# A change to a kernel

A Trainium2 kernel in raw Bass. Each change is traced through the code before it is run; then its result is given, and at the end why.

## The inputs

From the reference program:

~~~python
kernel_name = 'mk_adaln_attn_ffn_d2_seqx_r8_88fc5b'
~~~

The reference program's inputs, by name, type and shape:

~~~text
x: float32 [32, 32, 128]
itok_B_0_8: int32 [32]
itok_B_2_61: int32 [32]
itok_B_0_2: int32 [32]
L0_cond_W1: float32 [10, 128, 32]
L0_cond_b1: float32 [10, 32]
L0_cond_W2: float32 [10, 32, 128]
L0_cond_b2: float32 [10, 128]
L0_cond_gamma: float32 [10, 128]
L0_cond_beta: float32 [10, 128]
L0_attn_Wq: float32 [128, 128]
L0_attn_bq: float32 [128]
L0_attn_Wk: float32 [128, 128]
L0_attn_bk: float32 [128]
L0_attn_Wv: float32 [128, 128]
L0_attn_bv: float32 [128]
L0_attn_Wo: float32 [128, 128]
L0_attn_bo: float32 [128]
L0_cond2_weight: float32 [64, 128, 128]
L0_cond2_bias: float32 [64, 128]
L0_ffn_W1: float32 [128, 512]
L0_ffn_b1: float32 [512]
L0_ffn_A1: float32 [3, 128, 8]
L0_ffn_B1: float32 [3, 8, 512]
L0_ffn_R1: float32 [128, 3]
L0_ffn_W2: float32 [512, 128]
L0_ffn_b2: float32 [128]
L0_ffn_A2: float32 [3, 512, 8]
L0_ffn_B2: float32 [3, 8, 128]
L0_ffn_R2: float32 [512, 3]
L1_cond_expert_wi: float32 [4, 128, 512]
L1_cond_expert_wo: float32 [4, 512, 128]
L1_cond_share_wi: float32 [3, 128, 512]
L1_cond_share_wo: float32 [3, 512, 128]
L1_cond_gate_vecs: float32 [3, 4]
L1_cond_gate_w1: float32 [512, 128]
L1_cond_gate_w2: float32 [128, 4]
L1_attn_Wq: float32 [8, 128, 128]
L1_attn_bq: float32 [8, 128]
L1_attn_Wk: float32 [8, 128, 128]
L1_attn_bk: float32 [8, 128]
L1_attn_Wv: float32 [8, 128, 128]
L1_attn_bv: float32 [8, 128]
L1_attn_Wo: float32 [8, 128, 128]
L1_attn_bo: float32 [8, 128]
L1_attn_ln1_s: float32 [8, 128]
L1_attn_ln1_b: float32 [8, 128]
L1_attn_W1: float32 [8, 128, 512]
L1_attn_b1: float32 [8, 512]
L1_attn_W2: float32 [8, 512, 128]
L1_attn_b2: float32 [8, 128]
L1_attn_ln2_s: float32 [8, 128]
L1_attn_ln2_b: float32 [8, 128]
L1_cond2_wi: float32 [5, 128, 512]
L1_cond2_wo: float32 [5, 512, 128]
L1_cond2_swi: float32 [2, 128, 512]
L1_cond2_swo: float32 [2, 512, 128]
L1_cond2_g1: float32 [384, 128]
L1_cond2_g2: float32 [128, 3]
L1_ffn_q_node_w: float32 [15, 128]
L1_ffn_q_node_b: float32 [15]
L1_ffn_q_w1: float32 [16, 128, 64]
L1_ffn_q_b1: float32 [16, 64]
L1_ffn_q_w2: float32 [16, 64, 128]
L1_ffn_q_b2: float32 [16, 128]
L1_ffn_k_node_w: float32 [15, 128]
L1_ffn_k_node_b: float32 [15]
L1_ffn_k_w1: float32 [16, 128, 64]
L1_ffn_k_b1: float32 [16, 64]
L1_ffn_k_w2: float32 [16, 64, 128]
L1_ffn_k_b2: float32 [16, 128]
L1_ffn_v_node_w: float32 [15, 128]
L1_ffn_v_node_b: float32 [15]
L1_ffn_v_w1: float32 [16, 128, 64]
L1_ffn_v_b1: float32 [16, 64]
L1_ffn_v_w2: float32 [16, 64, 128]
L1_ffn_v_b2: float32 [16, 128]
~~~

## The kernel

This version passes the check below. Parts that the changes do not touch are left out, as marked.

~~~python
from contextlib import ExitStack
import numpy as np
import concourse.bass as bass
from concourse import mybir
F32 = mybir.dt.float32
BF16 = mybir.dt.bfloat16
F32R = mybir.dt.float32r
I32 = mybir.dt.int32
ALU = mybir.AluOpType
ACT = mybir.ActivationFunctionType
AX_X = mybir.AxisListType.X
P = 128
B, S, D = 32, 32, 128
HALVES = (0, 1)
HB = B // 2
HT = HB * S
TILES = HT // P
# ... lines 18 to 20 left out
HEADS, HD = 16, 8
QUAD = 32
HPQ = QUAD // HD
HG = HEADS // HPQ
# ... lines 25 to 27 left out
FF = 512
FC = FF // P
ME, MR = 3, 8
MER = ME * MR
L1E, L1S = 4, 3
TYPES = 3
L2S = 2
LAYERS = 8
TREES, LEAVES, LEAFW = 3, 16, 64
# ... lines 37 to 43 left out
R_LEAF = LV * LAYERS
R_ADAPT = 0
# ... lines 46 to 51 left out
K_IDENT, K_ROPEQ, K_ROPEK, K_VMASK = 32, 32 + P, 32 + 2 * P, 32 + 3 * P
# ... lines 53 to 83 left out
    def step(self, ins):
        ins.then_inc(self.sem, 1)
        self.n += 1
    def sync(self):
        self.eng.wait_ge(self.sem, self.n if self.base is None else self.base + self.n)
    def link(self, ins):
        self.step(ins)
        self.sync()
# ... lines 92 to 98 left out
def network(nc, I, konst, out):
    ctx = ExitStack()
    with ctx:
        def sb(name, shape, dt=F32):
            return ctx.enter_context(nc.sbuf_tensor(name, shape, dt))
        kc = sb("kc", [P, K_END])
        ident, rope_q, rope_k = (kc[:, k:k + P] for k in (K_IDENT, K_ROPEQ, K_ROPEK))
# ... lines 106 to 113 left out
        minus_half = sb("minus_half", [P, TILES])
# ... lines 115 to 119 left out
        type_mask = sb("type_mask", [P, TYPES, B])
# ... lines 121 to 126 left out
        rope_bias = sb("rope_bias", [P, 2])
        key_bias = sb("key_bias", [P, HG])
        token_bias = sb("token_bias", [1, D])
# ... lines 130 to 137 stand in the diff
        gate1 = sb("gate1", [P, L1S + 1, D])
        gate2 = sb("gate2", [P, L1S + 1])
        gate1b = sb("gate1b", [P, L2S + 1, D])
        gate2b = sb("gate2b", [P, L2S + 1])
        gvec = sb("gvec", [TYPES, 3, L1E])
        gred = sb("gred", [TYPES, 4])
        type_coef = sb("type_coef", [P, L1E, B])
# ... lines 145 to 155 left out
        cf = sb("cf", [P, 2, HT])
# ... lines 157 to 160 left out
        rv = sb("rv", [P, 2, TILES])
        rstd = sb("rstd", [P, 2, TILES])
# ... lines 163 to 178 stand in the diff
        selt = sb("selt", [TREES * QUAD, 2, HT])
        selb = sb("selb", [TREES * QUAD, 2, HT], BF16)
        with ExitStack() as once:
# ... lines 182 to 187 left out
            arena = sb_once("arena", [P, NE1, 2, FF])
            Z = [sb_once(f"z{h}", [P, 16, HT]) for h in HALVES]
# ... lines 190 to 194 left out
        arena_r = sb("arena_r", [P, NE1, 2, FF], F32R)
        Z_R = []
# ... lines 197 to 202 stand in the diff
        row_parts = Z[1][0:1, 8:14, :].bitcast(BF16).rearrange("p a n -> p (a n)")
        gwide = Z[0][0:TYPES, 11, :].rearrange("p (e n) -> p e n", e=L1E)
        ps = [ctx.enter_context(nc.psum_tensor(f"ps{h}", [P, BANKS, HT], F32)) for h in HALVES]
# ... lines 206 to 209 left out
        S_ = Sems()
        names = """ld_rb p_rb p_own ld_const ld_ids ld_x ld_rows0 ld_rows ld_a1 ld_a ld_b ld_cat ld_c ld_d ld_gv ld_e ld_f0 ld_f1 ld_g ld_h st_out
            dve k_mem p_mm p_mmc p_keyb p_hot
# ... lines 213 to 223 stand in the diff
        block = ctx.enter_context(nc.Block())
        def w_tree(t):
            w = tree_v[:, :] if t == 2 else big[:, t * 2 * LFC * P:(t + 1) * 2 * LFC * P]
            return w.rearrange("p (a c n) -> p a c n", a=2, c=LFC)
        def tok(h, i):
            return slice(i * P, (i + 1) * P)
        def z(h, n, k=1):
            return Z[h][:, n, :] if k == 1 else Z[h][:, n:n + k, :]
        def by_batch(ap):
            return ap.rearrange("p (b s) -> p b s", s=S)
        def row_part(n):
            return row_parts[:, n * 2 * LAYERS * D:(n + 1) * 2 * LAYERS * D]
        def spread(ap, n):
            return ap.unsqueeze(len(ap.shape)).to_broadcast([*ap.shape, n])
# ... lines 238 to 241 left out
        def norm_count(l, h, n):
            first = isinstance(l, int) and l == 0
            last = isinstance(l, int) and l == LAYERS - 1
# ... lines 245 to 265 left out
        def _(sp):
            def load(dst, src, sem):
                sp.dma_start(dst, src).then_inc(S_[sem], 16)
            def row(name):
                return I[name].rearrange("(a n) -> a n", a=1)
# ... lines 271 to 304 left out
            sp.wait_ge(S_["p_rb"], 5)
            for part in range(3):
                load(bias3[part:part + 1, :, :].rearrange("p l d -> p (l d)"), row_part(part), "ld_rb")
            sp.wait_ge(S_["ld_ids"], 48)
# ... lines 309 to 313 left out
            load(gvec[:, 0, :], I["L1_cond_gate_vecs"], "ld_gv")
            for e in range(ME):
                load(ar1[:, e * MR:(e + 1) * MR], I["L0_ffn_A1"][e], "ld_d")
# ... lines 317 to 326 stand in the diff
                load(arena[:, at:at + n, 0, :], I[wi][0:n].rearrange("e d f -> d e f"), sem)
# ... lines 328 to 335 stand in the diff
                one = bass.ds(l, 1)
                for n, q in enumerate("qkvo"):
                    load(wl[s][:, n * D:(n + 1) * D].rearrange("p (a n) -> p a n", a=1),
# ... lines 339 to 347 left out
            sp.wait_ge(S_["ld_rb"], 16 * 5)
            sp.wait_ge(S_["p_mmc"], PREP["cols"])
# ... lines 350 to 353 left out
            sp.wait_ge(S_["dve"], 2)
# ... lines 355 to 358 left out
            sp.wait_ge(S_["c_mm"], 2)
            for t, q in enumerate("qkv"):
                load(w_tree(t)[:, 0].rearrange("p c (a n) -> p (c a) n", a=P // LEAFW),
# ... lines 362 to 369 stand in the diff
                    load_layer(it * 2 + (2 + s), s)
            for h in HALVES:
                sp.wait_ge(S_["h_fin"], h + 1)
                sp.dma_start(out.rearrange("b s d -> (b s) d").rearrange("(n p) d -> p n d", p=P)
                             [:, h * TILES:(h + 1) * TILES, :], yt[:, h]).then_inc(S_["st_out"], 16)
            sp.wait_ge(S_["st_out"], 32)
        @block.gpsimd
        def _(pool):
            nc.gpsimd.memset(filler[:, :], 0.0).then_inc(S_["k_mem"], 1)
            nc.gpsimd.memset(rows0[:, :], 0.0).then_inc(S_["k_mem"], 1)
# ... lines 380 to 389 stand in the diff
                                        ).then_inc(S_["rstd"], 1)
            for h in HALVES:
                root(h + 1, h)
            for n in range(2 * NG):
# ... lines 394 to 399 left out
                nc.gpsimd.tensor_copy(z(h, g % 3).rearrange("p (b j s) -> p b j s", b=GB, j=HPQ),
                                      src.unsqueeze(2).to_broadcast([P, GB, HPQ, S])).then_inc(S_["b_rep"], 1)
            own = Chain(pool, S_["p_own"])
            def split(whole, part, sem):
                own.link(nc.gpsimd.tensor_copy(part(0), whole))
                nc.gpsimd.tensor_tensor(part(1), whole, part(0), ALU.subtract).then_inc(S_[sem], 1)
            def split_weights(k, ffns):
                for f in ffns:
                    if f >= 2:
# ... lines 409 to 414 stand in the diff
                for h, m, n in ((1, l, 0), (0, l, 1), (0, l + 1, 0), (1, l, 1)):
                    root(norm_count(m, h, n) + 2, h)
# ... lines 417 to 421 left out
            last = LAYERS - 1
            for h, n in ((1, 0), (0, 1)):
                root(norm_count(last, h, n) + 2, h)
            pool.wait_ge(S_["ld_g"], 16 * (4 + L2S + TYPES))
# ... lines 426 to 431 left out
            for h in HALVES:
                pool.wait_ge(S_["g_out"], h + 1)
                split(cf[:, h], lambda part: (xn_r, xf_r)[part][:, h], "h_xl")
        @block.scalar
        def _(act):
            def copy(dst, src, sem):
                nc.scalar.activation(dst, src, ACT.Copy).then_inc(S_[sem], 1)
# ... lines 439 to 445 left out
            for c in range(LCH):
                m = min(P, LANGS * ADIM - c * P)
                for h in HALVES:
                    act.wait_ge(S_["a_hid"], 2 * c + h + 1)
                    nc.scalar.activation(z(h, c)[0:m, :], ps[h][0:m, c, :], ACT.Relu,
                                         bias=cols0[0:m, R_ADAPT + c:R_ADAPT + c + 1]).then_inc(S_["a_relu"], 1)
# ... lines 452 to 466 left out
            for n in range(2 * NG):
# ... lines 468 to 474 left out
                nc.scalar.activation(z(h, 4 + g), z(h, 4 + g), ACT.Exp).then_inc(S_["b_exp"], 1)
            for h in HALVES:
                act.wait_ge(S_["b_ctx"], h + 1)
                linear(z(h, 0), ps[h][:, 1, :], cols0[:, R_L0V:R_L0V + 1]).then_inc(S_["b_ctxc"], 1)
# ... lines 479 to 499 stand in the diff
            for h in HALVES:
# ... lines 501 to 528 stand in the diff
            def feature_maps(l, h, s):
                nc.scalar.preload_act_table_set("natural_log_exp_and_others")
                for bank, bias, dst, sem in ((2, V_BK, 6, "f_k"), (0, V_BQ, 4, "f_q")):
                    act.wait_ge(S_[sem], l * 2 + (h + 1))
                    nc.scalar.activation(z(h, dst), ps[h][:, bank, :], ACT.Exp, bias=col(bias, s)).then_inc(S_["f_exp"], 1)
# ... lines 534 to 536 left out
            def ratio(l, h):
# ... lines 538 to 541 left out
                nc.scalar.activation(z(h, 10), z(h, 10), ACT.Exp, scale=-1.0).then_inc(S_["f_ratio"], 1)
# ... lines 543 to 545 left out
            def affine(l, h, s):
                act.wait_ge(S_["f_tr"], norm_count(l, h, 0))
                linear(cf[:, h], ps[h][:, 1, :], col(V_B1, s), col(V_S1, s)).then_inc(S_["f_x"], 1)
            def gelu_h(l, h, s, chunks):
                for c in chunks:
                    act.wait_ge(S_["f_w1"], l * (2 * FC) + (h * FC + c + 1))
                    nc.scalar.activation(z(h, c), ps[h][:, FFN_BANK[c], :], ACT.Gelu_apprx_tanh,
                                         bias=col(V_FF + c, s)).then_inc(S_["f_h"], 1)
# ... lines 554 to 579 left out
            last = LAYERS - 1
            segment(last, 1, 1, last, 0, 1)
# ... lines 582 to 588 stand in the diff
            experts("g", L2S + TYPES, L2S)
            act.wait_ge(S_["p_mm"], PREP["node"])
            copy(node_t[:, :], ps[1][:, 1, 0:TREES * LEAVES], "p_mmc")
# ... lines 592 to 598 left out
            for n in range(TREES * LFC):
                t, c = divmod(n, LFC)
                for h in HALVES:
# ... lines 602 to 604 left out
                    nc.scalar.activation(z(h, 4 + n % 3), ps[h][:, n % 2, :], ACT.Relu,
                                         bias=cols[:, R_LEAF + n:R_LEAF + n + 1]).then_inc(S_["h_relu"], 1)
# ... lines 607 to 611 left out
            for h in HALVES:
                act.wait_ge(S_["h_sub"], h + 1)
                nc.scalar.activation(z(h, 3)[:, 0:HT // 4], z(h, 3)[:, 0:HT // 4], ACT.Exp,
                                     scale=float(1.0 / np.sqrt(D))).then_inc(S_["h_exp"], 1)
        @block.vector
        def _(dve):
# ... lines 618 to 647 left out
                V.tensor_scalar(rv[:, h, :], mv[:, h, :, 1], eps, None, ALU.add).then_inc(S_["var"], 1)
# ... lines 649 to 713 left out
            def residual(h, src, old, new, sem):
                V.tensor_tensor(new[:, h].rearrange("p i d -> p (i d)"), src, old[:, h].rearrange("p i d -> p (i d)"),
                                ALU.add).then_inc(S_[sem], 1)
            for h in HALVES:
                dve.wait_ge(S_["b_out"], h + 1)
                residual(h, ps[h][:, 2, :], xt[0], xt[1], "b_res")
            for h in HALVES:
# ... lines 721 to 733 stand in the diff
                    own.link(V.scalar_tensor_tensor(logit[:, h], logit[:, h], 1.0 / MR,
# ... lines 735 to 748 stand in the diff
                                            ALU.mult, ALU.mult))
            V.tensor_copy(gwide[:, :, :], spread(gvec[:, 2, :], P)).then_inc(S_["p_gw"], 1)
            mixture(1)
            for h in HALVES:
                dve.wait_ge(S_["d_out"], h + 1)
                residual(h, ps[h][:, 1, :], xt[1], xt[0], "d_res")
            def x_rest(k, copied, bank):
# ... lines 756 to 822 stand in the diff
                ksum, kv = small[:, h, 0:HB], small[:, h, HB:2 * HB]
                dve.wait_ge(S_["f_exp"], l * 4 + (2 * h + 1))
                own.link(V.tensor_scalar(z(h, 6), z(h, 6), 1.0, 1.0, ALU.min, ALU.subtract))
# ... lines 826 to 843 left out
            def values(l, h):
                dve.wait_ge(S_["f_ratio"], l * 2 + (h + 1))
                V.scalar_tensor_tensor(by_batch(z(h, 12)), by_batch(z(h, 10)), 1.0, spread(small2[:, h, 2 * HB:3 * HB], S),
                                       ALU.subtract, ALU.mult).then_inc(S_["f_u"], 1)
# ... lines 848 to 873 left out
            lead = own.n
# ... lines 875 to 882 left out
            last = LAYERS - 1
# ... lines 884 to 886 left out
            norm_scale(last, 1, 1)
            affine(last, 1, 1)
            for h in HALVES:
# ... lines 890 to 897 stand in the diff
                sc = ps[h][:, 0, 0:TILES * 64].rearrange("p (i k) -> p i k", i=TILES)[:, :, 0:TREES * LEAVES]
                d = dec[:, h]
                own.link(V.tensor_scalar(d.rearrange("p (i t) k -> p i (t k)", i=TILES), sc, 0.0, None, ALU.is_ge))
# ... lines 901 to 903 left out
                at, new, first = 0, 2, 1
                while first < NODES:
                    k = first + 1
                    src = r[:, :, at:at + k]
                    if 2 * k == LEAVES:
                        dst = sel[:, h].rearrange("p i t k -> p (i t) k")[:, :, 0:LEAVES]
                    else:
                        dst = r[:, :, new:new + 2 * k]
# ... lines 912 to 918 left out
                    at, new, first = new, new + 2 * k, first + k
            for h in HALVES:
                dve.wait_ge(S_["h_stc"], h + 1)
                V.tensor_copy(selb[:, h], selt[:, h]).then_inc(S_["h_stb"], 1)
            for n in range(TREES * LFC):
                t, c = divmod(n, LFC)
                for h in HALVES:
                    dve.wait_ge(S_["h_lbc"], 2 * t + h + 1)
                    dve.wait_ge(S_["h_relu"], 2 * n + h + 1)
                    V.scalar_tensor_tensor(z(h, 8 + n % 3), z(h, 12 + t), kc[:, K_LEAF + c:K_LEAF + c + 1], z(h, 4 + n % 3),
                                           ALU.is_equal, ALU.mult).then_inc(S_["h_mask"], 1)
# ... lines 930 to 954 left out
        def _(pe):
            T = nc.tensor
            def turn(dst, srcs, sem, n=P, m=P):
                for i, s in enumerate(srcs):
                    ins = T.transpose(dst[:, i * P:(i + 1) * P], s, ident)
                ins.then_inc(S_[sem], 1)
            def keep_warm(n, bank):
                for _ in range(n):
                    T.matmul(bank, filler[:, :].to_broadcast([P, P]), filler[:, :].to_broadcast([P, HT]), start=True, stop=True)
# ... lines 964 to 1038 left out
            def context(n):
# ... lines 1040 to 1042 left out
                for b in range(GB):
                    for q in range(HG):
                        r = slice(q * QUAD, (q + 1) * QUAD)
                        at = (b * HG + q) * S
# ... lines 1047 to 1058 left out
            for h in HALVES:
                pe.wait_ge(S_["b_ctxc"], h + 1)
                for i in range(TILES):
                    dst = ps[h][:, 2, tok(h, i)]
# ... lines 1063 to 1070 left out
            for h in HALVES:
                pe.wait_ge(S_["b_xf"], h + 1)
                for b in range(HB):
# ... lines 1074 to 1156 stand in the diff
                        pe.wait_ge(S_[k + "_w"], f + 1)
                    for h in HALVES:
                        if n == 0:
# ... lines 1160 to 1166 left out
                def output(n):
                    f, c = items[n]
# ... lines 1169 to 1178 stand in the diff
                        if c == FC - 1:
                            ins.then_inc(S_[k + "_acc"], 1)
# ... lines 1181 to 1201 stand in the diff
                turn(ps[h][:, 3, :], [cf[:, h][:, tok(h, i)] for i in range(TILES)], "f_ft")
            def project(l, h, s, n):
# ... lines 1204 to 1224 left out
            def ffn_in(l, h, s, chunks):
                for c in chunks:
                    if c == 3:
                        pe.wait_ge(S_["f_h"], l * (2 * FC) + (h * FC + 1))
# ... lines 1229 to 1283 left out
            last = LAYERS - 1
# ... lines 1285 to 1294 left out
            turns_back(last, 1, 1)
            for h in HALVES:
# ... lines 1297 to 1305 stand in the diff
            keep_warm(8, ps[0][:, 1, :])
            for h in HALVES:
                pe.wait_ge(S_["g_out"], h + 1)
                for i in range(TILES):
                    dst = ps[h][:, 0, i * 64:i * 64 + TREES * LEAVES]
# ... lines 1311 to 1338 left out
            def leaf_output(n):
                t, c = divmod(n, LFC)
                r = slice(t * QUAD, t * QUAD + LEAVES)
                for h in HALVES:
                    bank = ps[h][:, 2 + t % 2, :]
# ... lines 1344 to 1399 left out
~~~

## The check

Each version is built for the chip and then run in the instruction-level simulator with its race detector on. The run must end, and the outputs must be finite and agree with the reference within bounds. A version can fail by a data race, a semaphore race, a deadlock, NaN or inf, wrong values, a read of memory that it has not written, or a refusal by the build. The simulator fills memory that was never written with NaN and refuses most reads of bytes that still belong to an earlier tile.

## Change 1, to the kernel above

~~~diff
--- before.py
+++ after.py
@@ -130,8 +130,7 @@
         cat_bias = sb("cat_bias", [CATS, D])
         ar1 = sb("ar1", [P, MER + ME])
         ar2 = sb("ar2", [P, FC, MER + ME])
-        b1aug = sb("b1aug", [MER + 1, FF])
-        b2aug = sb("b2aug", [MER + 1, D])
+        lora_r = sb("lora_r", [3 * QUAD, FF + D], F32R)
         w1f = sb("w1f", [P, FF])
         w2f = sb("w2f", [P, FC, D])
         NE1 = L1S + L1E
@@ -163,16 +162,11 @@
         small = sb("small", [P, 2, 64])
         small2 = sb("small2", [P, 2, 64])
         logit = sb("logit", [P, 2, TILES, ME])
-        zg = sb("zg", [P, 2, TILES, QUAD])
-        zgt = sb("zgt", [QUAD, 2, HT])
-        gx = sb("gx", [P, B])
-        gh = sb("gh", [P, FC * B])
-        gy = sb("gy", [P, B])
-        grel = sb("grel", [P, B])
-        gate2w = sb("gate2w", [P, 4, P])
-        gsm = sb("gsm", [P, 3, B])
-        gexp = sb("gexp", [P, 4, B])
-        gcol = sb("gcol", [P, 4, B])
+        zgt = sb("zgt", [3 * QUAD, 2, HT], F32R)
+        gsm = sb("gsm", [HB, 2, 16])
+        gwb = sb("gwb", [HB, 2, 4, P])
+        gcol = sb("gcol", [P, 2, 4, HB])
+        grel = sb("grel", [P, 2, HB])
         dec = sb("dec", [P, 2, TILES * TREES, LEAVES])
         reach = sb("reach", [P, 2, TILES * TREES, 16])
         sel = sb("sel", [P, 2, TILES, TREES, QUAD])
@@ -197,6 +191,8 @@
         for h in HALVES:
             sb(f"z_low{h}", [P, 4, HT])
             Z_R.append(sb(f"zr{h}", [P, 12, HT], F32R))
+        lora = selt[:, :, :].rearrange("p h n -> p (h n)")[:, 0:FF + D]
+        zg = [Z[h][:, 10, 0:TILES * P].rearrange("p (i r k) -> p i r k", i=TILES, r=P // QUAD) for h in HALVES]
         lang_tok = Z[0][0:16, 14:16, :].rearrange("p a (b s) -> p (a b) s", s=S)
         w_nat = Z[1][:, 14, :].rearrange("p (n d) -> p n d", n=4)
         row_bias = Z[1][0:1, 4:8, :].rearrange("p a n -> p (a n)")
@@ -213,11 +209,11 @@
             p_gw
             x_tr x_f a_hid a_relu a_mask a_out a_tr a_cond var rstd xn
             b_qk b_k b_rep b_qe b_vr b_vx b_sc b_sub b_exp b_pt b_ctx b_ctxc b_out b_res b_tr b_xf
-            c_mm c_out d_r1 d_z d_e d_zt d_ztc d_hid d_relu d_r2 d_out d_res d_tr d_xf
-            e_xl e_w e_hid e_hi e_lo e_acc e_accc e_accd e_gx e_p1 e_p1c e_p2 e_p2c e_sum e_g1 e_g1c e_g2 e_gw e_gl e_ge e_out
+            c_mm c_out d_r1 d_z d_e d_zi d_w d_zt d_ztc d_zl d_hid d_relu d_r2 d_out d_res d_tr d_xf
+            e_xl e_w e_hid e_hi e_lo e_acc e_accc e_accd e_sum e_g1 e_g1c e_g2 e_ge e_gw e_gb e_gbc e_out
             f_q f_k f_v f_vb f_exp f_ln f_den f_ratio f_u f_o f_og f_tr f_x f_y f_ft f_w1 f_h f_w2 f_w2g
             g_res g_tr g_xf
-            g_xl g_w g_hid g_hi g_lo g_acc g_accc g_accd g_gx g_p1 g_p1c g_p2 g_p2c g_sum g_g1 g_g1c g_g2 g_gw g_gl g_ge g_out
+            g_xl g_w g_hid g_hi g_lo g_acc g_accc g_accd g_sum g_g1 g_g1c g_g2 g_ge g_gw g_gb g_gbc g_out
             h_w h_xl h_sc h_sel h_st h_stc h_stb h_lb h_lbc h_hid h_relu h_mask h_acc h_accc h_s h_sub h_exp h_pt h_o h_fin"""
         for n in names.split():
             S_[n]
@@ -317,10 +313,12 @@
                 load(ar2[:, :, e * MR:(e + 1) * MR], I["L0_ffn_A2"][e].rearrange("(c p) r -> p c r", p=P), "ld_d")
             load(ar1[:, MER:MER + ME], I["L0_ffn_R1"], "ld_d")
             load(ar2[:, :, MER:MER + ME], I["L0_ffn_R2"].rearrange("(c p) e -> p c e", p=P), "ld_d")
-            load(b1aug[0:MER, :], I["L0_ffn_B1"].rearrange("e r n -> (e r) n"), "ld_d")
-            load(b1aug[MER:MER + 1, :], row("L0_ffn_b1"), "ld_d")
-            load(b2aug[0:MER, :], I["L0_ffn_B2"].rearrange("e r n -> (e r) n"), "ld_d")
-            load(b2aug[MER:MER + 1, :], row("L0_ffn_b2"), "ld_d")
+            sp.wait_ge(S_["k_mem"], 7)
+            for r in range(0, 3 * QUAD, QUAD):
+                load(lora[r:r + MER, 0:FF], I["L0_ffn_B1"].rearrange("e r n -> (e r) n"), "ld_d")
+                load(lora[r + MER:r + MER + 1, 0:FF], row("L0_ffn_b1"), "ld_d")
+                load(lora[r:r + MER, FF:], I["L0_ffn_B2"].rearrange("e r n -> (e r) n"), "ld_d")
+                load(lora[r + MER:r + MER + 1, FF:], row("L0_ffn_b2"), "ld_d")
             load(w1f[:, :], I["L0_ffn_W1"], "ld_d")
             load(w2f[:, :, :], I["L0_ffn_W2"].rearrange("(c p) n -> p c n", p=P), "ld_d")
             def load_ffns(wi, wo, n, at, sem):
@@ -328,8 +326,8 @@
                 for e in range(n):
                     load(arena[:, at + e, 1, :].rearrange("p (c n) -> p c n", c=FC),
                          I[wo][e].rearrange("(c p) n -> p c n", p=P), sem)
-            load_ffns("L1_cond_expert_wi", "L1_cond_expert_wo", L1E, 0, "ld_e")
-            load_ffns("L1_cond_share_wi", "L1_cond_share_wo", L1S, L1E, "ld_e")
+            load_ffns("L1_cond_share_wi", "L1_cond_share_wo", L1S, 0, "ld_e")
+            load_ffns("L1_cond_expert_wi", "L1_cond_expert_wo", L1E, L1S, "ld_e")
             load(gate1[:, :, :], I["L1_cond_gate_w1"].rearrange("(c p) n -> p c n", p=P), "ld_e")
             load(gate2[:, :], I["L1_cond_gate_w2"], "ld_e")
             def load_layer(l, s):
@@ -362,8 +360,8 @@
                      I[f"L1_ffn_{q}_w1"].rearrange("l d n -> d l n"), "ld_h")
                 load(w_tree(t)[:, 1], I[f"L1_ffn_{q}_w2"].rearrange("(c a) n d -> (a n) c d", a=P // LEAFW), "ld_h")
             sp.wait_ge(S_["e_acc"], 2 * NE1)
-            load_ffns("L1_cond2_wi", "L1_cond2_wo", TYPES, 0, "ld_g")
-            load_ffns("L1_cond2_swi", "L1_cond2_swo", L2S, TYPES, "ld_g")
+            load_ffns("L1_cond2_swi", "L1_cond2_swo", L2S, 0, "ld_g")
+            load_ffns("L1_cond2_wi", "L1_cond2_wo", TYPES, L2S, "ld_g")
             with sp.Fori(0, LAYERS // 2 - 1) as it:
                 for s in range(2):
                     sp.wait_ge(S_["f_y"], it * 4 + (2 * s + 2))
@@ -380,10 +378,8 @@
             nc.gpsimd.memset(rows[:, :], 0.0).then_inc(S_["k_mem"], 1)
             nc.gpsimd.memset(ones[:, :], 1.0).then_inc(S_["k_mem"], 1)
             nc.gpsimd.memset(minus_half[:, :], -0.5).then_inc(S_["k_mem"], 1)
-            nc.gpsimd.memset(zg[:, :, :, :], 0.0).then_inc(S_["k_mem"], 1)
             nc.gpsimd.memset(ones3[:, :], 1.0).then_inc(S_["k_mem"], 1)
-            pool.wait_ge(S_["k_mem"], 7)
-            nc.gpsimd.memset(zg[:, :, :, MER:MER + 1], 1.0).then_inc(S_["k_mem"], 1)
+            nc.gpsimd.memset(lora[:, :], 0.0).then_inc(S_["k_mem"], 1)
             def root(n, half):
                 pool.wait_ge(S_["var"], n)
                 nc.gpsimd.tensor_tensor(rstd[:, half, :], rv[:, half, :], minus_half[:, :], ALU.pow
@@ -409,6 +405,13 @@
                         pool.wait_ge(S_[k + "_acc"], 2 * (f - 1))
                     split(arena[:, f].rearrange("p a n -> p (a n)"), lambda part: w_part(f, part), k + "_w")
             pool.wait_ge(S_["b_ctx"], 2)
+            for h in HALVES:
+                own.link(nc.gpsimd.memset(zg[h], 0.0))
+                nc.gpsimd.memset(zg[h][:, :, 0:3, MER:MER + 1], 1.0).then_inc(S_["d_zi"], 1)
+            pool.wait_ge(S_["ld_d"], 16 * (2 * ME + 16))
+            own.link(nc.gpsimd.tensor_copy(lora_r[:, :], lora[:, :]))
+            low = slice(2 * QUAD, 3 * QUAD)
+            nc.gpsimd.tensor_tensor(lora_r[low, :], lora[low, :], lora_r[low, :], ALU.subtract).then_inc(S_["d_w"], 1)
             pool.wait_ge(S_["ld_e"], 16 * (4 + L1S + L1E))
             split_weights("e", range(NE1))
             def layer(l):
@@ -479,21 +482,21 @@
             for h in HALVES:
                 act.wait_ge(S_["b_tr"], h + 1)
                 copy(xf[:, h], ps[h][:, 3, :], "b_xf")
-            def mixture(r):
-                for h in HALVES:
-                    act.wait_ge(S_["d_z"], 2 * (2 * r + h) + 1)
-                    nc.scalar.activation(logit[:, h], logit[:, h], ACT.Exp).then_inc(S_["d_e"], 1)
-                for h in HALVES:
-                    act.wait_ge(S_["d_zt"], 2 * r + h + 1)
-                    copy(zgt[:, h], ps[h][0:QUAD, 3, :], "d_ztc")
-            mixture(0)
             act.wait_ge(S_["p_gw"], 1)
             nc.scalar.activation(gvec[:, 1, :], gvec[:, 1, :], ACT.Exp, scale=10.0,
                                  accum_out=gred[:, 1:2]).then_inc(S_["p_gw"], 1)
-            for c in range(FC):
-                for h in HALVES:
-                    act.wait_ge(S_["d_hid"], 2 * c + h + 1)
-                    nc.scalar.activation(z(h, c), ps[h][:, c % 3, :], ACT.Relu).then_inc(S_["d_relu"], 1)
+            def mixture(r):
+                for h in HALVES:
+                    act.wait_ge(S_["d_z"], 4 * r + h + 1)
+                    nc.scalar.activation(logit[:, h], logit[:, h], ACT.Exp).then_inc(S_["d_e"], 1)
+                for h in HALVES:
+                    act.wait_ge(S_["d_zt"], 2 * r + h + 1)
+                    copy(zgt[:, h], ps[h][0:3 * QUAD, 3, :], "d_ztc")
+            mixture(0)
+            for h in HALVES:
+                for c in range(FC):
+                    act.wait_ge(S_["d_hid"], h * FC + c + 1)
+                    nc.scalar.activation(z(h, c), ps[h][:, c, :], ACT.Relu).then_inc(S_["d_relu"], 1)
             mixture(1)
             act.wait_ge(S_["p_mm"], PREP["coef"])
             copy(type_coef[:, :, :].rearrange("p e b -> p (e b)"), ps[0][:, 2, 0:L1E * B], "p_mmc")
@@ -501,28 +504,25 @@
                 act.wait_ge(S_["d_tr"], h + 1)
                 copy(x_part(h, 0), ps[h][:, 3, :], "d_xf")
             def experts(k, n_ffns, shares):
-                lead, last = n_ffns - shares, n_ffns - 1
                 for n, (f, c) in enumerate(ffn_items(n_ffns)):
-                    if (f, c) == (last, 2):
-                        act.wait_ge(S_[k + "_g1"], 1)
-                        nc.scalar.activation(grel[:, :], ps[0][:, 3, 0:B], ACT.Relu).then_inc(S_[k + "_g1c"], 1)
                     for h in HALVES:
                         act.wait_ge(S_[k + "_hid"], 2 * n + h + 1)
                         nc.scalar.activation(hidden_part(h, n, 0), ps[h][:, n % 2, :], ACT.Relu).then_inc(S_[k + "_hi"], 1)
-                    if n == 1:
-                        act.wait_ge(S_[k + "_p1"], 1)
-                        nc.scalar.activation(gh[:, :], ps[0][:, 3, 0:FC * B], ACT.Relu).then_inc(S_[k + "_p1c"], 1)
-                    if n == 3:
-                        act.wait_ge(S_[k + "_p2"], 1)
-                        copy(gy[:, :], ps[0][:, 3, FC * B - B:FC * B], k + "_p2c")
-                    if (f, c) == (last, 2):
-                        act.wait_ge(S_[k + "_gl"], 1)
-                        nc.scalar.activation(gexp[:, 0:shares + 1, :], gexp[:, 0:shares + 1, :], ACT.Exp
-                                             ).then_inc(S_[k + "_ge"], 1)
-                    if c == 0 and f > lead:
+                    if c == 0 and 0 < f <= shares:
                         for h in HALVES:
                             act.wait_ge(S_[k + "_acc"], 2 * (f - 1) + h + 1)
-                            copy(z(h, f - 1 - lead), ps[h][:, 2 + (f - 1) % 2, :], k + "_accc")
+                            copy(z(h, f - 1), ps[h][:, 2 + (f - 1) % 2, :], k + "_accc")
+                for h in HALVES:
+                    act.wait_ge(S_[k + "_g1"], h + 1)
+                    nc.scalar.activation(grel[:, h], ps[h][:, 0, 0:HB], ACT.Relu).then_inc(S_[k + "_g1c"], 1)
+                for h in HALVES:
+                    act.wait_ge(S_[k + "_g2"], 2 * h + 2)
+                    nc.scalar.activation(gsm[:, h, 4:5 + shares], ps[h][0:HB, 1, 0:shares + 1], ACT.Exp,
+                                         bias=gsm[:, h, 8:9], accum_out=gsm[:, h, 9:10]).then_inc(S_[k + "_ge"], 1)
+                for h in HALVES:
+                    act.wait_ge(S_[k + "_gb"], h + 1)
+                    copy(gcol[:, h, 0:shares + 1, :].rearrange("p a b -> p (a b)"),
+                         ps[h][:, 2, 0:(shares + 1) * HB], k + "_gbc")
             experts("e", NE1, L1S)
             def col(r, s):
                 return vl[s][:, r:r + 1]
@@ -582,7 +582,6 @@
             affine(last, 1, 1)
             gelu_h(last, 1, 1, range(FC))
             gelu_f(last, 1)
-            nc.scalar.preload_act_table_set("natural_log_exp_and_others")
             for h in HALVES:
                 act.wait_ge(S_["g_tr"], h + 1)
                 copy(x_part(h, 0), ps[h][:, 2, :], "g_xf")
@@ -721,13 +720,17 @@
                 dve.wait_ge(S_["c_mm"], h + 1)
                 V.tensor_tensor(by_batch(cf[:, h]), by_batch(ps[h][:, 0, :]), spread(cbias_b[:, h * HB:(h + 1) * HB], S),
                                 ALU.add).then_inc(S_["c_out"], 1)
+            dve.wait_ge(S_["ld_gv"], 16)
+            own.link(V.tensor_reduce(gred[:, 0:1], gvec[:, 0, :], AX_X, ALU.max))
+            V.tensor_scalar(gvec[:, 1, :], gvec[:, 0, :], gred[:, 0:1], None, ALU.subtract).then_inc(S_["p_gw"], 1)
             def mixture(r):
-                zr = [ps[h][:, (1, 0)[r], :].rearrange("p (i k) -> p i k", i=TILES) for h in HALVES]
+                zr = [ps[h][:, (3, 0)[r], :].rearrange("p (i k) -> p i k", i=TILES) for h in HALVES]
                 for h in HALVES:
                     dve.wait_ge(S_[("d_r1", "d_r2")[r]], h + 1)
                     own.link(V.tensor_reduce(small[:, h, 0:TILES], zr[h][:, :, MER:MER + ME], AX_X, ALU.max))
                     V.tensor_tensor(logit[:, h], zr[h][:, :, MER:MER + ME], spread(small[:, h, 0:TILES], ME), ALU.subtract
                                     ).then_inc(S_["d_z"], 1)
+                for h in HALVES:
                     dve.wait_ge(S_["d_e"], 2 * r + h + 1)
                     own.link(V.tensor_reduce(small[:, h, 4:4 + TILES], logit[:, h], AX_X, ALU.add))
                     own.link(V.reciprocal(small[:, h, 8:8 + TILES], small[:, h, 4:4 + TILES]))
@@ -735,14 +738,17 @@
                                                     spread(small[:, h, 8:8 + TILES], ME), ALU.mult, ALU.mult))
                     if r == 1:
                         dve.wait_ge(S_["d_zt"], h + 1)
-                    V.tensor_tensor(zg[:, h, :, 0:MER].rearrange("p i (e r) -> p i e r", e=ME),
-                                    zr[h][:, :, 0:MER].rearrange("p i (e r) -> p i e r", e=ME),
-                                    spread(logit[:, h], MR), ALU.mult).then_inc(S_["d_z"], 1)
-            dve.wait_ge(S_["k_mem"], 8)
+                    own.link(V.tensor_tensor(zg[h][:, :, 0, 0:MER].rearrange("p i (e r) -> p i e r", e=ME),
+                                             zr[h][:, :, 0:MER].rearrange("p i (e r) -> p i e r", e=ME),
+                                             spread(logit[:, h], MR), ALU.mult))
+                    V.tensor_copy(zg[h][:, :, 1:3, 0:MER], zg[h][:, :, 0:1, 0:MER].to_broadcast([P, TILES, 2, MER])
+                                  ).then_inc(S_["d_z"], 1)
+                rest = slice(QUAD, 2 * QUAD)
+                for h in HALVES:
+                    dve.wait_ge(S_["d_ztc"], 2 * r + h + 1)
+                    V.tensor_tensor(zgt[rest, h], ps[h][rest, 3, :], zgt[rest, h], ALU.subtract).then_inc(S_["d_zl"], 1)
+            dve.wait_ge(S_["d_zi"], 2)
             mixture(0)
-            dve.wait_ge(S_["ld_gv"], 16)
-            own.link(V.tensor_reduce(gred[:, 0:1], gvec[:, 0, :], AX_X, ALU.max))
-            V.tensor_scalar(gvec[:, 1, :], gvec[:, 0, :], gred[:, 0:1], None, ALU.subtract).then_inc(S_["p_gw"], 1)
             dve.wait_ge(S_["p_gw"], 2)
             own.link(V.reciprocal(gred[:, 2:3], gred[:, 1:2]))
             own.link(V.scalar_tensor_tensor(gvec[:, 2, :], gvec[:, 1, :], gred[:, 2:3], kc[0:TYPES, K_BAND:K_BAND + L1E],
@@ -756,67 +762,52 @@
                 for h in HALVES:
                     dve.wait_ge(S_[copied], h + 1)
                     V.tensor_tensor(x_part(h, 1), ps[h][:, bank, :], x_part(h, 0), ALU.subtract).then_inc(S_[k + "_xl"], 1)
-                for h in HALVES:
-                    V.tensor_copy(gx[:, h * HB:(h + 1) * HB], by_batch(ps[h][:, bank, :])[:, :, 0]).then_inc(S_[k + "_gx"], 1)
             x_rest("e", "d_xf", 3)
-            def experts(k, n_ffns, shares, coef, second):
-                lead, last, m = n_ffns - shares, n_ffns - 1, shares + 1
+            def experts(k, n_ffns, shares, coef):
                 def weigh(e):
                     for h in HALVES:
-                        total = z(h, shares)
+                        total, g = z(h, shares), shares + e
                         product = total if e == 0 else yt[:, h].rearrange("p i d -> p (i d)")
-                        dve.wait_ge(S_[k + "_acc"], 2 * e + h + 1)
-                        V.tensor_tensor(by_batch(product), by_batch(ps[h][:, 2 + e % 2, :]),
+                        dve.wait_ge(S_[k + "_acc"], 2 * g + h + 1)
+                        V.tensor_tensor(by_batch(product), by_batch(ps[h][:, 2 + g % 2, :]),
                                         spread(coef[:, e, h * HB:(h + 1) * HB], S), ALU.mult).then_inc(S_[k + "_accd"], 1)
                         if e > 0:
                             dve.wait_ge(S_[k + "_accd"], 2 * e + h + 1)
                             ins = V.tensor_tensor(total, total, product, ALU.add)
-                            if e == lead - 1:
+                            if g == n_ffns - 1:
                                 ins.then_inc(S_[k + "_sum"], 1)
                             else:
                                 own.step(ins)
                     own.sync()
-                def gates():
-                    logits = ps[0][:, 3, B:B + m * B].rearrange("p (j b) -> p j b", j=m)
-                    ge = gexp[:, 0:m, :]
-                    dve.wait_ge(S_[k + "_g2"], 1)
-                    own.link(V.tensor_reduce(gsm[:, 0, :], logits.rearrange("p j b -> p b j"), AX_X, ALU.max))
-                    V.tensor_tensor(ge, logits, gsm[:, 0:1, :].to_broadcast([P, m, B]), ALU.subtract
-                                    ).then_inc(S_[k + "_gl"], 1)
-                    dve.wait_ge(S_[k + "_ge"], 1)
-                    own.link(V.tensor_reduce(gsm[:, 1, :], ge.rearrange("p j b -> p b j"), AX_X, ALU.add))
-                    own.link(V.reciprocal(gsm[:, 2, :], gsm[:, 1, :]))
-                    own.link(V.tensor_tensor(gcol[:, 0:m, :], ge, gsm[:, 2:3, :].to_broadcast([P, m, B]), ALU.mult))
-                def gate(h, j):
-                    return spread(gcol[:, j, h * HB:(h + 1) * HB], S)
-                def gated(h):
-                    for j in range(m - 1):
-                        g = shares if j == 0 else j - 1
-                        own.step(V.tensor_tensor(by_batch(z(h, g)), by_batch(z(h, g)), gate(h, j), ALU.mult))
-                    own.sync()
-                    for j in range(1, m - 1):
-                        own.link(V.tensor_tensor(z(h, shares), z(h, shares), z(h, j - 1), ALU.add))
                 for n, (f, c) in enumerate(ffn_items(n_ffns)):
                     for h in HALVES:
                         dve.wait_ge(S_[k + "_hi"], 2 * n + h + 1)
                         V.scalar_tensor_tensor(hidden_part(h, n, 1), ps[h][:, n % 2, :], 0.0, hidden_part(h, n, 0),
                                                ALU.max, ALU.subtract).then_inc(S_[k + "_lo"], 1)
-                    if n == 0:
-                        V.tensor_copy(gate2w[:, 0:m, :], spread(second[:, 0:m], P)).then_inc(S_[k + "_gw"], 1)
-                    if c == 0 and 0 < f <= lead:
-                        weigh(f - 1)
-                    if (f, c) == (last, 2):
-                        gates()
-                for h in HALVES:
-                    gated(h)
-                for h in HALVES:
-                    dve.wait_ge(S_[k + "_acc"], 2 * last + h + 1)
-                    own.link(V.tensor_tensor(by_batch(z(h, shares - 1)), by_batch(ps[h][:, 2 + last % 2, :]), gate(h, shares),
-                                             ALU.mult))
-                    V.tensor_tensor(cf[:, h], z(h, shares), z(h, shares - 1), ALU.add).then_inc(S_[k + "_out"], 1)
+                    if c == 0 and f > shares:
+                        weigh(f - 1 - shares)
+                weigh(n_ffns - 1 - shares)
+                m = shares + 1
+                for h in HALVES:
+                    dve.wait_ge(S_[k + "_g2"], 2 * h + 1)
+                    V.tensor_reduce(gsm[:, h, 8:9], ps[h][0:HB, 1, 0:m], AX_X, ALU.max, negate=True
+                                    ).then_inc(S_[k + "_g2"], 1)
+                for h in HALVES:
+                    dve.wait_ge(S_[k + "_ge"], h + 1)
+                    own.link(V.reciprocal(gsm[:, h, 10:11], gsm[:, h, 9:10]))
+                    own.link(V.tensor_scalar(gsm[:, h, 0:m], gsm[:, h, 4:4 + m], gsm[:, h, 10:11], None, ALU.mult))
+                    V.tensor_copy(gwb[:, h, 0:m, :], spread(gsm[:, h, 0:m], P)).then_inc(S_[k + "_gw"], 1)
+                for h in HALVES:
+                    dve.wait_ge(S_[k + "_gbc"], h + 1)
+                    for j in range(m):
+                        g = shares if j == 0 else j - 1
+                        own.step(V.tensor_tensor(by_batch(z(h, g)), by_batch(z(h, g)), spread(gcol[:, h, j, :], S), ALU.mult))
+                    own.sync()
+                    for j in range(1, m - 1):
+                        own.link(V.tensor_tensor(z(h, 0), z(h, 0), z(h, j), ALU.add))
+                    V.tensor_tensor(cf[:, h], z(h, 0), z(h, m - 1), ALU.add).then_inc(S_[k + "_out"], 1)
             dve.wait_ge(S_["p_mmc"], PREP["coef"])
-            dve.wait_ge(S_["ld_e"], 16 * (4 + L1S + L1E))
-            experts("e", NE1, L1S, type_coef, gate2)
+            experts("e", NE1, L1S, type_coef)
             def col(r, s):
                 return vl[s][:, r:r + 1]
             def keys(l, h, s):
@@ -890,8 +881,7 @@
                 dve.wait_ge(S_["f_ft"], norm_count(last, h, 1) + 2)
                 residual(h, ps[h][:, 3, :], xt[0], xt[1], "g_res")
             x_rest("g", "g_xf", 2)
-            dve.wait_ge(S_["ld_g"], 16 * (4 + L2S + TYPES))
-            experts("g", L2S + TYPES, L2S, type_mask, gate2b)
+            experts("g", L2S + TYPES, L2S, type_mask)
             own.step(V.memset(sel[:, :, :, :, :], 0.0))
             for h in HALVES:
                 dve.wait_ge(S_["h_sc"], h + 1)
@@ -1074,83 +1064,66 @@
                     ins = T.matmul(batch(ps[h][:, 0, :], b), w_cat[:, h * HB + b, :], batch(xf[:, h], b),
                                    start=True, stop=True)
                 ins.then_inc(S_["c_mm"], 1)
-            pe.wait_ge(S_["ld_d"], 16 * (2 * ME + 8))
+            pe.wait_ge(S_["ld_d"], 16 * (2 * ME + 16))
             for h in HALVES:
                 pe.wait_ge(S_["c_out"], h + 1)
                 for i in range(TILES):
-                    ins = T.matmul(ps[h][:, 1, i * P:i * P + MER + ME], cf[:, h][:, tok(h, i)], ar1[:, :], start=True, stop=True)
+                    ins = T.matmul(ps[h][:, 3, i * P:i * P + MER + ME], cf[:, h][:, tok(h, i)], ar1[:, :], start=True, stop=True)
                 ins.then_inc(S_["d_r1"], 1)
-            def turn_parts(r):
-                keep_warm(4, ps[0][:, 2, :])
-                for h in HALVES:
-                    pe.wait_ge(S_["d_z"], 2 * (2 * r + h) + 2)
-                    turn(ps[h][0:QUAD, 3, :], [zg[:, h, i, :] for i in range(TILES)], "d_zt")
-            turn_parts(0)
-            for c in range(FC):
-                for h in HALVES:
-                    if c == 0:
-                        pe.wait_ge(S_["d_ztc"], h + 1)
-                    if c >= 3:
-                        pe.wait_ge(S_["d_relu"], 2 * (c - 3) + h + 1)
-                    dst = ps[h][:, c % 3, :]
-                    T.matmul(dst, w1f[:, c * P:(c + 1) * P], cf[:, h], start=True, stop=False)
-                    T.matmul(dst, b1aug[:, c * P:(c + 1) * P], zgt[0:MER + 1, h], start=False, stop=True
+            def base_in(c, h):
+                T.matmul(ps[h][:, c, :], w1f[:, c * P:(c + 1) * P], cf[:, h], start=True, stop=False)
+            def turn_parts(r, h):
+                pe.wait_ge(S_["d_z"], 4 * r + 3 + h)
+                for i in range(TILES):
+                    ins = T.transpose(ps[h][0:3 * QUAD, 3, tok(h, i)], zg[h][:, i, 0:3].rearrange("p r k -> p (r k)"), ident)
+                ins.then_inc(S_["d_zt"], 1)
+            for c in range(FC - 1):
+                for h in HALVES:
+                    base_in(c, h)
+            for h in HALVES:
+                turn_parts(0, h)
+            pe.wait_ge(S_["d_w"], 1)
+            for h in HALVES:
+                pe.wait_ge(S_["d_zl"], h + 1)
+                for c in range(FC):
+                    if c == FC - 1:
+                        base_in(c, h)
+                    T.matmul(ps[h][:, c, :], lora_r[:, c * P:(c + 1) * P], zgt[:, h], start=False, stop=True
                              ).then_inc(S_["d_hid"], 1)
             for h in HALVES:
-                pe.wait_ge(S_["d_relu"], 2 * (FC - 1) + h + 1)
+                pe.wait_ge(S_["d_relu"], (h + 1) * FC)
                 for i in range(TILES):
                     for c in range(FC):
                         ins = T.matmul(ps[h][:, 0, i * P:i * P + MER + ME], z(h, c)[:, tok(h, i)], ar2[:, c, :],
                                        start=(c == 0), stop=(c == FC - 1))
                 ins.then_inc(S_["d_r2"], 1)
-            turn_parts(1)
-            for h in HALVES:
-                pe.wait_ge(S_["d_ztc"], 2 + h + 1)
-                for i in range(TILES):
-                    dst = ps[h][:, 1, tok(h, i)]
-                    for c in range(FC):
-                        T.matmul(dst, z(h, c)[:, tok(h, i)], w2f[:, c, :], start=(c == 0), stop=False)
-                    ins = T.matmul(dst, zgt[0:MER + 1, h, tok(h, i)], b2aug[:, :], start=False, stop=True)
-                ins.then_inc(S_["d_out"], 1)
             pe.wait_ge(S_["p_gw"], 3)
             for e in range(L1E):
                 ins = T.matmul(ps[0][:, 2, e * B:(e + 1) * B], gwide[:, e, :], type_hot[0:TYPES, :], start=True, stop=True)
             ins.then_inc(S_["p_mm"], 1)
+            def base_out(h, tiles):
+                for i in tiles:
+                    for c in range(FC):
+                        T.matmul(ps[h][:, 1, tok(h, i)], z(h, c)[:, tok(h, i)], w2f[:, c, :],
+                                 start=(i == 0 and c == 0), stop=False, skip_group_check=True)
+            def lora_out(h):
+                pe.wait_ge(S_["d_zl"], 2 + h + 1)
+                for i in range(TILES):
+                    ins = T.matmul(ps[h][:, 1, tok(h, i)], zgt[:, h, tok(h, i)], lora_r[:, FF:],
+                                   start=False, stop=(i == TILES - 1), skip_group_check=True)
+                ins.then_inc(S_["d_out"], 1)
+            base_out(0, range(TILES))
+            for h in HALVES:
+                turn_parts(1, h)
+            base_out(1, range(TILES // 2))
+            lora_out(0)
+            base_out(1, range(TILES // 2, TILES))
+            lora_out(1)
             for h in HALVES:
                 pe.wait_ge(S_["d_res"], h + 1)
                 turn(ps[h][:, 3, :], [xt[0][:, h, i, :] for i in range(TILES)], "d_tr")
-            def experts(k, n_ffns, shares, g1):
+            def experts(k, n_ffns, shares, g1, g2):
                 items = ffn_items(n_ffns)
-                lead, last = n_ffns - shares, n_ffns - 1
-                def first_hidden():
-                    pe.wait_ge(S_[k + "_gx"], 2)
-                    for c in range(FC):
-                        ins = T.matmul(ps[0][:, 3, c * B:(c + 1) * B], arena[:, last, 0, c * P:(c + 1) * P], gx[:, :],
-                                       start=True, stop=True)
-                    ins.then_inc(S_[k + "_p1"], 1)
-                def first_output():
-                    pe.wait_ge(S_[k + "_p1c"], 1)
-                    for c in range(FC):
-                        ins = T.matmul(ps[0][:, 3, FC * B - B:FC * B], arena[:, last, 1, c * P:(c + 1) * P],
-                                       gh[:, c * B:(c + 1) * B], start=(c == 0), stop=(c == FC - 1))
-                    ins.then_inc(S_[k + "_p2"], 1)
-                def gate_hidden():
-                    pe.wait_ge(S_[k + "_sum"], 2)
-                    pe.wait_ge(S_[k + "_accc"], 2 * (shares - 1))
-                    pe.wait_ge(S_[k + "_p2c"], 1)
-                    for h in HALVES:
-                        at = slice(h * HB, (h + 1) * HB)
-                        for j in range(shares + 1):
-                            g = shares if j == 0 else j - 1
-                            y = gy[:, at] if j == shares else by_batch(z(h, g))[:, :, 0]
-                            ins = T.matmul(ps[0][:, 3, at], g1[:, j, :], y, start=(j == 0), stop=(j == shares))
-                    ins.then_inc(S_[k + "_g1"], 1)
-                def gate_logits():
-                    pe.wait_ge(S_[k + "_g1c"], 1)
-                    pe.wait_ge(S_[k + "_gw"], 1)
-                    for j in range(shares + 1):
-                        ins = T.matmul(ps[0][:, 3, (j + 1) * B:(j + 2) * B], gate2w[:, j, :], grel[:, :], start=True, stop=True)
-                    ins.then_inc(S_[k + "_g2"], 1)
                 def hidden(n):
                     f, c = items[n]
                     if c == 0:
@@ -1169,10 +1142,10 @@
                     for h in HALVES:
                         pe.wait_ge(S_[k + "_lo"], 2 * n + h + 1)
                         if c == 0 and f >= 2:
-                            if f - 2 < lead:
-                                pe.wait_ge(S_[k + "_accd"], 2 * (f - 2) + h + 1)
+                            if f - 2 < shares:
+                                pe.wait_ge(S_[k + "_accc"], 2 * (f - 2) + h + 1)
                             else:
-                                pe.wait_ge(S_[k + "_accc"], 2 * (f - 2 - lead) + h + 1)
+                                pe.wait_ge(S_[k + "_accd"], 2 * (f - 2 - shares) + h + 1)
                         for m, (a, b) in enumerate(CROSS):
                             ins = T.matmul(ps[h][:, 2 + f % 2, :], w_part(f, a)[:, FF + c * P:FF + (c + 1) * P],
                                            hidden_part(h, n, b), start=(c == 0 and m == 0), stop=(c == FC - 1 and m == 2))
@@ -1181,21 +1154,32 @@
                 for n in range(len(items) + 1):
                     if n < len(items):
                         hidden(n)
-                    if n == 1:
-                        first_hidden()
-                    if n == 3:
-                        first_output()
-                    if n == len(items) - 2:
-                        gate_logits()
                     if n >= 1:
-                        if n == 5:
-                            pe.wait_ge(S_[k + "_p2c"], 1)
                         output(n - 1)
-                    if n == len(items) - 3:
-                        gate_hidden()
+                for h in HALVES:
+                    pe.wait_ge(S_[k + "_accc"], 2 * (shares - 1) + h + 1)
+                    pe.wait_ge(S_[k + "_sum"], h + 1)
+                    for j in range(shares + 1):
+                        g = shares if j == 0 else j - 1
+                        ins = T.matmul(ps[h][:, 0, 0:HB], g1[:, j, :], by_batch(z(h, g))[:, :, 0],
+                                       start=(j == 0), stop=(j == shares))
+                    ins.then_inc(S_[k + "_g1"], 1)
+                for h in HALVES:
+                    pe.wait_ge(S_[k + "_g1c"], h + 1)
+                    if h == 1:
+                        pe.wait_ge(S_[k + "_g2"], 2)
+                    T.matmul(ps[h][0:HB, 1, 0:shares + 1], grel[:, h], g2[:, :], start=True, stop=True
+                             ).then_inc(S_[k + "_g2"], 1)
+                keep_warm(6, ps[0][:, 3, :])
+                for h in HALVES:
+                    pe.wait_ge(S_[k + "_gw"], h + 1)
+                    for j in range(shares + 1):
+                        ins = T.matmul(ps[h][:, 2, j * HB:(j + 1) * HB], gwb[:, h, j, :], ident[0:HB, 0:HB],
+                                       start=True, stop=True)
+                    ins.then_inc(S_[k + "_gb"], 1)
             pe.wait_ge(S_["ld_e"], 16 * (4 + L1S + L1E))
             pe.wait_ge(S_["p_mmc"], PREP["coef"])
-            experts("e", NE1, L1S, gate1)
+            experts("e", NE1, L1S, gate1, gate2)
             for h in HALVES:
                 keep_warm(12, ps[0][:, 1, :])
                 pe.wait_ge(S_["e_out"], h + 1)
@@ -1297,9 +1281,9 @@
                 pe.wait_ge(S_["g_res"], h + 1)
                 turn(ps[h][:, 2, :], [xt[1][:, h, i, :] for i in range(TILES)], "g_tr")
             pe.wait_ge(S_["ld_g"], 16 * (4 + L2S + TYPES))
-            experts("g", L2S + TYPES, L2S, gate1b)
+            experts("g", L2S + TYPES, L2S, gate1b, gate2b)
             pe.wait_ge(S_["ld_h"], 16 * 15)
-            pe.wait_ge(S_["g_out"], 1)
+            pe.wait_ge(S_["g_gbc"], 2)
             T.transpose(ps[1][:, 1, 0:TREES * LEAVES], node_rows[:, :], ident[0:TREES * LEAVES, 0:TREES * LEAVES]
                         ).then_inc(S_["p_mm"], 1)
             pe.wait_ge(S_["p_mmc"], PREP["node"])
~~~

### Trace

1. Hunks, in order.
   - Allocations: `b1aug`, `b2aug`, `zg`, `gx`, `gh`, `gy`, `gate2w`, `gexp` go. `lora_r` [96, 640] F32R and `gwb` come. `zgt`, `gsm`, `gcol`, `grel` change shape.
   - Aliases: `lora` lies over `selt`; `zg[h]` is `Z[h]` slot 10.
   - Semaphores: `d_zi d_w d_zl e_gb e_gbc g_gb g_gbc` are new; the gx, p1, p2 and gl names go.
   - SP: twelve `lora` loads, `k_mem` wait 7, shares loaded first in the arena.
   - Pool: `lora` memset, zg memsets, `lora_r` high/low split.
   - ACT, DVE, PE: `mixture`, the L0 FFN, and `experts` with per-half gates in banks 0, 1, 2. One table preload goes. The node transpose waits `g_gbc` 2.

2. Space. Removed bytes per partition: 2048+512+1024+4096+128+512+128+128+2048+384+512+512 = 12032. Added: 2560+4096+128+4096+512+128 = 11520. The total shrinks. `lora` needs 640 of the 1024 columns of `selt`, and 96 rows match `TREES * QUAD`.

3. Load counts. `ld_d`: 6 loads in the expert loop, 2 for R1 and R2, 3*4 = 12 for `lora`, 2 for w1f and w2f. That is 22 = 2*ME+16, what Pool and PE wait for. `k_mem` now has filler, rows0, rows, ones, minus_half, ones3, lora = 7. The `sp` wait of 7 covers the zeroing before the loads. Other `k_mem` waits are in omitted lines; the one printed wait for 8 is removed.

4. LoRA values. `lora_r` rows 0-31, 32-63 and 64-95 first hold rounded B; rows 64-95 then become B minus rounded B, after `own.link`. `zgt` rows 0-31 and 64-95 hold rounded zg, and `zgt[rest, h]` holds the remainder. The products are hi·hi + lo·hi + hi·lo. Row 24 carries the ones and the bias. Are rows 25-31 NaN? `memset(zg[h], 0.0)` and `memset(lora[:, :], 0.0)` make them zero. Both operands of the matmul are F32R, K=96. Pool touches only SBUF here.

5. Mixture counts. `d_z` gains 4 per r: 1 and 2 for logits, 3 and 4 for zg. ACT waits 4r+h+1 (1, 2; 5, 6). PE waits 4r+3+h (3, 4; 7, 8). `d_e` is 2r+h+1. `d_zl` waits are 1, 2 and then 3, 4. In r=1 DVE rewrites zg only after `d_zt` h+1, so the first transposes have read it. The ones column 24 is outside 0:MER and stays. `d_zi` 2 covers both memset pairs.

6. Is slot 10 free when Pool clears it? Pool waits `b_ctx` 2, when both halves' context matmuls are complete. `gwide` is slot 11. The other attention slots and the wait that closes the `row_parts` use of `Z[1][0:1, 8:14]` for Pool are in omitted lines. Printed later writes are slots 0-3 only, so nothing printed conflicts.

7. PSUM in the FFN. Bank 3: `d_r1` writes, DVE reads, PE transposes after `d_z` 3+h, ACT copies, DVE subtracts rows 32-63 after `d_ztc`, and `base_in(3, h)` follows `d_zl` h+1. ACT and DVE therefore do not meet on it. Bank 0 was read for `c_out`, and `d_r1` waits for both halves. Bank 1 was read before `b_ctxc`. Bank 2's residual precedes the transpose whose copy is `b_xf`, though those PE lines are omitted. `d_hid` is h*4+c+1 on both sides: 1, 4, 8.

8. Does `start=(i == 0 and c == 0)` leave stale sums for i=1? The Trainium skill's PSUM page says a first_mm clears the bits of the whole 2 KiB bank, so columns 128-511 are overwritten at c=0 and then added to. `lora_out` adds with start False. For h=1 the work is interleaved only with `ps[0]`, another bank. Bank 1's earlier relu readers are covered by `d_relu` 4 and 8.

9. Deadlock around the gate vector. DVE posts `p_gw` 1 before `mixture(0)`; ACT waits 1 and posts 2; DVE waits 2 after `mixture(0)` and posts 3 before `mixture(1)`. PE waits 3 after `d_r2`, which needs only the relus. `ps[0]` bank 2 has been read by then, and the later `p_mmc` wait guards it before `experts`. No cycle appears.

10. Expert order, e: shares f=0,1,2, experts f=3..6. ACT copies f-1 at f=1,2,3 into z 0,1,2. DVE weighs e=0 at f=4, e=2 at f=6, and e=3 after the loop. Output f=2 waits `accc` 1,2; f=4 waits `accc` 5,6; f=5 waits `accd` 1,2; f=6 waits `accd` 3,4. Each names the bank's previous owner. At e=1 the add waits `accd` 3+h, product included. `sum` rises at g=6. For g: shares 0,1, experts 2,3,4; f=4 waits `accd` 1,2. PE reaches output(4f-1) before it needs the ACT work that follows, so it does not stall.

11. Gate semaphore `_g2`, written by two engines. PE makes 1, DVE waits 1 and makes 2, PE waits 2 and makes 3, DVE waits 3 and makes 4. ACT waits 2 and 4. Could another increment meet a wait? PE's second is behind `wait_ge(_g2, 2)` and DVE's second is behind 3, so the sequence is a single chain. It also keeps ACT's exp of `ps[h]` bank 1 behind the DVE maximum.

12. Gate data. Logits are [16, m] from grel[:, h] and g2. The negated maximum goes to column 8, exp to 4:4+m, sum to 9, reciprocal to 10; at m=4 none overlap. `gwb` is [16, m, 128]; against ident[0:16, 0:16] it gives column b = weight of b on every partition. Index j=0 is z(shares), others z(j-1), in matmul and multiply alike. The sum covers z0..z(m-1), for m=4 and m=3.

13. Banks after the loop. Bank 0 (n=26) and bank 1 (n=27) are read before `lo`, which PE waited for. Bank 2 (f=6) is released by `sum`. `keep_warm(6, ps[0][:, 3, :])` runs after both `sum` and `accc` waits, so f=5's bank is free. In g, bank 3 is f=3, likewise. The next `ps[0]` bank 1 warm-up follows `gw`, hence ACT's exp. The node transpose into `ps[1]` bank 1 follows `gw` 2 as well.

14. Remaining. SP reloads the arena after `e_acc` 14; raw PE arena reads are gone. DVE no longer reads gate2, so its `ld_e` wait has no user. The removed preload costs placement only, since the ScalarE page says the back end puts a load before an activation that needs one. `selt` is rewritten only at the leaves, long after `d_w`.

15. Weighing. No printed place fails. The riskiest new access is zg in slot 10, closed at its start by `pool.wait_ge(S_["b_ctx"], 2)` as far as printed lines go. Next is the `_g2` chain, closed by `pe.wait_ge(S_[k + "_g2"], 2)`. The forecast is a pass, with doubt left for the omitted users of slot 10 and of `k_mem`.

Verdict before the run: it passes the check (chance of passing: 80 in 100).

### Result

The version failed with a data race.

~~~text
RaceCondition: Single-core race (core 0)
READ(minus_half) without proper synchronization with prior op WRITE(minus_half) which is Pool instruction #9, but this READ is only synchronized with Pool instructions through #7.
Prior Instruction I-317 :  PL Memset out=[dt.float32@minus_half_set:[[4, 128], [1, 4]]] mode=Const constant=3204448256  update:S[k_mem]++1
Current Instruction I-321 :  PL TensorTensor wait:S[var]>=1 out=[dt.float32@rstd_set:[[8, 128], [1, 4]]] in=[dt.float32@rv_set:[[8, 128], [1, 4]], dt.float32@minus_half_set:[[4, 128], [1, 4]]] op=AluOpType.pow  update:S[rstd]++1
~~~

## Trying a fix

The message says that Pool's `TensorTensor` with `op=AluOpType.pow`, in `root`, reads `minus_half` while synchronized with Pool instructions only through #7; the memset of `minus_half` is Pool #9. That read waits only for `var`. Earlier, `pool.wait_ge(S_["k_mem"], 7)` stood before `root` and counted filler, rows0, rows, ones, minus_half, zg and ones3. The change deleted it together with the zg ones memset behind it, so Pool's issue order alone separates write and read. A repair must make Pool wait for at least the fifth `k_mem` increment before the first `root`. Placed after the `lora` memset with count 7, it covers all seven memsets, the one of `lora` included, which Pool itself reads later. SP's new wait for 7 does not order Pool.

~~~diff
--- before.py
+++ after.py
@@ -381,4 +381,5 @@
             nc.gpsimd.memset(ones3[:, :], 1.0).then_inc(S_["k_mem"], 1)
             nc.gpsimd.memset(lora[:, :], 0.0).then_inc(S_["k_mem"], 1)
+            pool.wait_ge(S_["k_mem"], 7)
             def root(n, half):
                 pool.wait_ge(S_["var"], n)
~~~

Seven Pool memsets raise `k_mem`, all issued before the wait, so 7 is reachable and every `root` comes after the completed write of `minus_half`. No space or semaphore count changes. The remaining risk is a second fault that this early race hid: the left-out users of slot 10, which Pool clears after `b_ctx` 2, the rewritten FFN and gate chains, or numerical error. The printed waits for those agree, so a pass is likelier than not. Chance of passing: 82 in 100.

The patched version failed with a data race.

~~~text
RaceCondition: Serialization hazard (Pool instruction with Q7 core 0 reading SBUF partitions 64-79 then Pool instruction with Q7 core 4 reading SBUF partitions 64-79): the earlier instruction is Pool instruction #28 and engine Pool is only synchronized with Pool instructions through #27 when the current instruction issues; two Q7 cores both reading, or both writing, the same 16 SBUF partitions at the same time can corrupt data and hang the Pool engine (seen on trn2 hardware). Make the Pool engine wait for the earlier instruction's completion before it issues the current one.
Earlier instruction:
I-347 :  PL TensorTensor wait:S[p_own]>=3 out=[dt.float32r@lora_r_set+40960:[[640, 32], [1, 640]]] in=[dt.float32@selt_set+65536:[[1024, 32], [1, 640]], dt.float32r@lora_r_set+40960:[[640, 32], [1, 640]]] op=AluOpType.subtract  update:S[d_w]++1
Current instruction:
[cut]
~~~

### A second try, on top of the first

The first fault is gone: the run passes every `root` up to Pool #28, and another fault that it hid now shows. The earlier instruction, #28, is the `d_w` subtraction over `low`, partitions 64-95. Q7 cores are counted from the operand's start partition, so core 0 serves 64-79 there. The current instruction is cut; it is likely the first arena copy of `split_weights("e", ...)`, the next one printed, which starts at partition 0, so core 4 serves 64-79. `own.link` waits for the copy, #27, but after the subtraction Pool waits only for `ld_e`, a load count. A repair must make Pool wait for #28 itself: `d_w` 1, directly behind it. No other printed Pool operand starts above partition 0.

~~~diff
--- before.py
+++ after.py
@@ -414,4 +414,5 @@
             low = slice(2 * QUAD, 3 * QUAD)
             nc.gpsimd.tensor_tensor(lora_r[low, :], lora[low, :], lora_r[low, :], ALU.subtract).then_inc(S_["d_w"], 1)
+            pool.wait_ge(S_["d_w"], 1)
             pool.wait_ge(S_["ld_e"], 16 * (4 + L1S + L1E))
             split_weights("e", range(NE1))
~~~

`d_w` is raised once, by the subtraction just issued, so the wait always ends and no later Pool instruction can overlap it. The copy before it is already closed by `own.link`, so both sides of the operand at partition 64 are ordered. No count or space changes. What remains is a third fault further on, in the `d_zl` subtraction, the gate chain or left-out lines; the printed counts there agree, which favours a pass. Chance of passing: 82 in 100.

The patched version passed the check.

The run confirms both waits in the simulator; the patched version was not run on a chip. The first hunk ran alone and cleared the first race, the second only on top of it. Both cure. Count 7 also waits for `ones3` and `lora`; a wait for 5 before `root` would cover `minus_half`. "SP's new wait for 7 does not order Pool" is too broad: from Pool's `ld_d` wait on, it does. The first try's "must make Pool wait" is too strict as well: a wait for 5 on the engine that posts `var`, before its first post, would also order `root`. Pool gives up overlap behind each wait; the `d_w` wait could also stand after the `ld_e` wait.

## Why change 1 failed

The rule behind the first race comes from the message: the checker does not take Pool program order as completion, so a wait must cover the write. Before the change, the wait that had been written for the overlapping zg ones memset also did this.

The second race follows from the Q7 cores being counted from the operand's start partition, and from the second message: two cores must not read, or write, the same 16 partitions at the same time, which it says was seen on trn2 hardware. The `low` subtraction was new with the change, so no earlier wait had covered it. The message is cut before it names the second instruction; that this is the first arena copy is inferred from the printed order.

On a chip (not run) harm looks unlikely. The GPSIMD page limits the stale read to partitions that a different core wrote, and both instructions span 128 partitions, so each core reads its own share. The page does not expressly promise the same-core case. This concerns the first race.

The trace in hindsight. Step 3 went wrong. It noted "the one printed wait for 8 is removed", which is the DVE wait, and otherwise checked only the SP wait. The Pool hunk that drops the zg memsets also removes `pool.wait_ge(S_["k_mem"], 7)`, and step 1 did not list that line either. So "Other `k_mem` waits are in omitted lines" is false: this one is printed in the diff. Step 3 never asked what the deleted wait had protected on Pool itself. Asking which wait covers each operand of `root` would have exposed the gap.

Step 4 missed the second fault. It followed the values through the subtraction and the `own.link` before it, but did not ask on which cores an operand that starts at partition 64 runs, or what holds back the next Pool instruction. Step 14 looked at what follows `d_w` only for `selt`. Step 15's "No printed place fails" is false for the same two places.

Step 6 says that the printed later writes are to slots 0-3 only. That is false: `feature_maps` writes slots 4 and 6, and `ratio` writes `z(h, 10)` itself. These writes come in the layers, after the zg use, and have no part in either race. In step 10, "output(4f-1)" is the last chunk of FFN f-1, which the loop issues right after `hidden(4f)`; that step holds. The byte sums of step 2 (12032 and 11520) and the 22 loads of step 3 recount correctly.

To carry over. When a change deletes a same-engine wait along with the buffer it was written for, list every earlier access, read or write, on that engine that the wait also covered, and find what still orders each later conflicting access to those bytes, be it a wait or an explicit drain on that engine or a chain through another. When it adds a Pool instruction, compare its operands' start partitions with those of the Pool instructions before and after it. Where two different cores would both read, or both write, the same 16 partitions, find what orders the later instruction behind the completion of the earlier one, be it a wait that covers the earlier one or an explicit drain on that engine or a chain through another.
